# A change to a kernel

A Trainium2 kernel in raw Bass. Each change is traced through the code before it is run; then its result is given, and at the end why.

## The inputs

From the reference program:

~~~python
kernel_name = 'mk_dlrm_tower_d1_rec_r8_ad3c55'
~~~

The reference program's inputs, by name, type and shape:

~~~text
dense_ctx: float32 [2048, 16]
ids: int32 [2048, 39]
tbl_0: float32 [125000, 16]
tbl_1: float32 [1250, 16]
tbl_2: float32 [1250, 16]
tbl_3: float32 [1000, 16]
tbl_4: float32 [12500, 16]
tbl_5: float32 [1250, 16]
tbl_6: float32 [1000, 16]
tbl_7: float32 [125000, 16]
tbl_8: float32 [12500, 16]
tbl_9: float32 [1250, 16]
tbl_10: float32 [12500, 16]
tbl_11: float32 [125000, 16]
tbl_12: float32 [125000, 16]
tbl_13: float32 [12500, 16]
tbl_14: float32 [12500, 16]
tbl_15: float32 [1000, 16]
tbl_16: float32 [125000, 16]
tbl_17: float32 [125000, 16]
tbl_18: float32 [12500, 16]
tbl_19: float32 [125000, 16]
tbl_20: float32 [12500, 16]
tbl_21: float32 [1000, 16]
tbl_22: float32 [125000, 16]
tbl_23: float32 [12500, 16]
tbl_24: float32 [1000, 16]
tbl_25: float32 [1250, 16]
tbl_26: float32 [12500, 16]
tbl_27: float32 [1250, 16]
tbl_28: float32 [125000, 16]
tbl_29: float32 [12500, 16]
tbl_30: float32 [1000, 16]
tbl_31: float32 [12500, 16]
tbl_32: float32 [1250, 16]
tbl_33: float32 [1250, 16]
tbl_34: float32 [1000, 16]
tbl_35: float32 [12500, 16]
tbl_36: float32 [125000, 16]
tbl_37: float32 [1000, 16]
tbl_38: float32 [1000, 16]
W_top1: float32 [272, 512]
b_top1: float32 [512]
W_top2: float32 [512, 256]
b_top2: float32 [256]
W_top3: float32 [256, 1]
L0_rec_w0: float32 [39, 39, 128]
L0_rec_w1: float32 [39, 64, 128]
L0_rec_w2: float32 [39, 64, 128]
L0_rec_b0: float32 [128]
L0_rec_b1: float32 [128]
L0_rec_b2: float32 [128]
~~~

## The kernel

This version passes the check below. Lines that stand in the diff are not repeated here, as marked.

~~~python
from contextlib import ExitStack
import concourse.bass as bass
from concourse import mybir
FP32 = mybir.dt.float32
FP32R = mybir.dt.float32r
I32 = mybir.dt.int32
ALU = mybir.AluOpType
ACT = mybir.ActivationFunctionType
B, F0, D = 2048, 39, 16
S = 128
HALF = S // 2
U1, U2, DENSE = 512, 256, 16
BT = B // 128
DQ = 4
SLOTS = BT * D // DQ
C = DQ * 128
HG, KG = 5, 4
# ... lines 18 to 60 stand in the diff
    if t < 0 or j != SUM_STEP[layer]:
        return None
    c = g - layer - (1 if layer == 2 else 0)
    return c if 0 <= c < SLOTS else None
def sums(t):
# ... lines 66 to 86 stand in the diff
        key = (events, n, j)
        if key not in _known:
            _known[key] = events(PER_IT * n + j)
        return _known[key]
    if isinstance(it, int):
        return at(it)
    assert at(1) > 0
    each = at(2) - at(1)
    assert all(at(n) == at(1) + (n - 1) * each for n in range(2, BT - 1))
    return it * each + (at(1) - each)
# ... lines 97 to 104 stand in the diff
            return ctx.enter_context(nc.sbuf_tensor(name, shape, dt))
        def sem(name):
            return ctx.enter_context(nc.semaphore(name))
        ids_sb = sb("ids_sb", [128, F0], I32)
        emb = sb("emb", [128, F0 * D])
        emb_now = sb("emb_now", [128, 2, F0, D])
        x_t = sb("x_t", [2 * F0, C])
        x_rep = sb("x_rep", [128, 4, HG, C])
        x_rep0 = sb("x_rep0", [128, C])
        x_rot = sb("x_rot", [128, NB0, C])
# ... lines 115 to 143 stand in the diff
        z = [ctx.enter_context(nc.psum_tensor(f"z{n}", [128, C], FP32)) for n in range(3)]
        rep = ctx.enter_context(nc.psum_tensor("rep", [128, 4, C], FP32))
        side = ctx.enter_context(nc.psum_tensor("side", [128, C], FP32))
        stage1 = prod[:, 0:2].rearrange("p r t c -> p (r t c)")[:, 0:KG * HG * S]
        stage2 = prod[:, 2:4].rearrange("p r t c -> p (r t c)")[:, 0:KG * HG * S]
        stage = {1: stage1.rearrange("p (k h s) -> p k h s", k=KG, h=HG),
                 2: stage2.rearrange("p (k h s) -> p k h s", k=KG, h=HG)}
# ... lines 151 to 161 stand in the diff
        ids_in = sem("ids_in")
        gathered = sem("gathered")
        emb_moved = sem("emb_moved")
        x_out = sem("x_out")
# ... lines 166 to 172 stand in the diff
        low_pool = sem("low_pool")
        contracted = sem("contracted")
# ... lines 175 to 181 stand in the diff
        y_free = sem("y_free")
        block = ctx.enter_context(nc.Block())
        def each_iteration(engine, body):
            body(0, range(PER_IT))
# ... lines 186 to 206 stand in the diff
                    rows = scratch[3 * t:3 * t + F0]
                    window = bass.AP(tensor=rows.tensor, offset=rows.offset, ap=[[C, F0], [C, 3], [1, C]])
                    sp.dma_start(x_rot[0:ROWS0, t], window).then_inc(x_in, 16)
# ... lines 210 to 258 stand in the diff
        def _(pool):
            def lookup(f):
                nc.gpsimd.indirect_dma_start(
                    emb[:, f * D:(f + 1) * D], None, tables[f],
# ... lines 263 to 270 stand in the diff
                nc.gpsimd.tensor_tensor(prod_l[:, j % RING, n], prod[:, j % RING, n],
                                        prod_h[:, j % RING, n].bitcast(FP32), ALU.subtract).then_inc(low_pool, 1)
            def add_up(it, j, layer):
                t = absolute(it, j)
                c = column_of(t, layer)
                if c is None:
                    return
                turn = count(sums, it, j)
                pool.wait_ge(layer_read, turn)
                wait(pool, summed, turn - 1)
                nc.gpsimd.tensor_tensor(half_sum[:].rearrange("p a b -> p (a b)"), r[layer][:, 0:256],
                                        r[layer][:, 256:512], ALU.add).then_inc(halved, 1)
                pool.wait_ge(halved, turn)
                if c % 4 == 0:
                    nc.gpsimd.tensor_tensor(acc[layer][:], half_sum[:, 0], half_sum[:, 1], ALU.add).then_inc(summed, 1)
                    return
                nc.gpsimd.tensor_tensor(dim_sum[:], half_sum[:, 0], half_sum[:, 1], ALU.add).then_inc(quartered, 1)
                pool.wait_ge(quartered, count(later_sums, it, j))
# ... lines 289 to 313 stand in the diff
                act.wait_ge(gathered, n * (16 * F0))
                nc.scalar.activation(emb_now[:].rearrange("p a f d -> p a (f d)"),
                                     emb[:].unsqueeze(1).to_broadcast([128, 2, F0 * D]), ACT.Copy).then_inc(emb_moved, 1)
            def x_side(it, n, sides_done):
                wait(act, x_out, n * 16)
                act.wait_ge(side_ready, sides_done)
                nc.scalar.activation(x_t[:], side[0:2 * F0, :], ACT.Copy).then_inc(side_read, 1)
            def top_side(it, n, sides_done):
                act.wait_ge(side_ready, sides_done)
                if n == 0:
                    for m in range(U1 // 128):
                        ins = nc.scalar.activation(h1[:, m], side[:, m * 128:(m + 1) * 128], ACT.Relu,
                                                   bias=bt1_sb[:, m:m + 1])
                elif n == 1:
                    for m in range(U2 // 128):
                        ins = nc.scalar.activation(h2[:, m], side[:, m * 128:(m + 1) * 128], ACT.Relu,
                                                   bias=bt2_sb[:, m:m + 1])
                else:
                    act.wait_ge(y_free, it * 16)
                    ins = nc.scalar.activation(y_sb[:], side[0:1, 0:128], ACT.Copy)
                ins.then_inc(side_read, 1)
            def read_layer(it, j, layer):
                t = absolute(it, j)
# ... lines 337 to 352 stand in the diff
                    g = t // STEPS
                    if j == 3 * STEPS + 1 and (not isinstance(it, int) or it < BT - 1):
# ... lines 355 to 365 stand in the diff
                        nc.scalar.activation(prod_h[:, j % RING, 0:ns], prod[:, j % RING, 0:ns],
                                             ACT.Copy).then_inc(rounded, 1)
            act.wait_ge(w0_sum, 1)
            for i, tile in enumerate(SPLIT0):
                ins = nc.scalar.activation(w0h[:, i], stage0a[:, tile], ACT.Copy)
# ... lines 371 to 377 stand in the diff
            x_side(0, 0, 1)
            each_iteration(act, body)
        @block.vector
        def _(dve):
            def multiply(it, j):
                t = absolute(it, j)
                if not has_chunk(t):
                    return
                g, (layer, first, n, _) = t // STEPS, CHUNKS[j % STEPS]
                dst = prod[:, j % RING, 0:n]
                if layer == 0 and first == 0:
                    dve.wait_ge(x_in, (it * 4 + (g % 4 + 1)) * (16 * X_LOADS))
                if layer == 0:
                    a = x_rep0[:].unsqueeze(1).to_broadcast([128, n, C])
                    b = x_rot[:, first:first + n]
                else:
                    kg, hg = first // HG, first % HG
                    a = x_rep[:, (g - layer) % 4, hg:hg + n]
# ... lines 396 to 434 stand in the diff
            dve.wait_ge(wh_ready, 1)
            for i, tile in enumerate(FULL0):
                nc.vector.tensor_copy(w0f[:, i], stage0a[:, tile])
            for i, tile in enumerate(SPLIT0):
                ins = nc.vector.tensor_tensor(w0l[:, i], stage0a[:, tile], w0h[:, i].bitcast(FP32), ALU.subtract)
# ... lines 440 to 446 stand in the diff
            dve.wait_ge(wl_ready, 3)
            each_iteration(dve, body)
        @block.tensor
        def _(pe):
            def x_side(g, sides_done):
                wait(pe, side_read, sides_done - 1)
                for i in range(DQ):
                    x = emb_now[:, :, :, g % 4 * DQ + i].rearrange("p a f -> p (a f)")
                    ins = nc.tensor.transpose(side[0:2 * F0, i * 128:(i + 1) * 128], x, ident[:])
                ins.then_inc(side_ready, 1)
            def top_side(it, n, sides_done):
# ... lines 458 to 469 stand in the diff
                            ins = nc.tensor.matmul(side[:, m * 128:(m + 1) * 128],
                                                   wt2_sb[:, k, m * 128:(m + 1) * 128], h1[:, k],
                                                   start=(k == 0), stop=(k == U1 // 128 - 1))
                else:
                    for k in range(U2 // 128):
# ... lines 475 to 492 stand in the diff
                    return
                layer, first, n, ns = CHUNKS[j % STEPS]
                k, place = j % STEPS, j % RING
                begin, end = k == FIRST[layer], k == LAST[layer]
                acc_z = z[layer][:]
                if begin:
                    wait(pe, layer_read, count(sums, it, j - k + SUM_STEP[layer] - (0 if layer == 2 else STEPS)))
# ... lines 500 to 506 stand in the diff
                if layer == 0:
# ... lines 508 to 519 stand in the diff
                    if np_ and i == ns - 1:
                        pe.wait_ge(low_pool, count(pool_subs, it, j))
                    ins = nc.tensor.matmul(acc_z, w_high[i], prod_l[:, place, i], start=False,
                                           stop=end and i == ns - 1)
                ins.then_inc(contracted, 1)
# ... lines 525 to 531 stand in the diff
                            pe.wait_ge(emb_moved, it + 2)
# ... lines 533 to 541 stand in the diff
            pe.wait_ge(wl_ready, 3)
            each_iteration(pe, body)
def kernel(**inputs):
    import numpy as np
    import concourse.bacc as bacc
    from concourse.bass_utils import run_bass_kernel_spmd
    def a(name):
        return np.asarray(inputs[name])
    order0 = np.concatenate([np.arange(HALF, S), np.arange(0, HALF)])
# ... lines 551 to 557 stand in the diff
            for h in range(F0):
                k, p = (h + delta) % F0, 3 * h + jj
                if delta <= F0 // 2:
                    w0a[p, tile] = w0[h, k]
                    if delta:
                        w0b[p, tile] = w0[k, h]
    w12 = []
    for name in ("L0_rec_w1", "L0_rec_w2"):
        w = a(name)
# ... lines 567 to 593 stand in the diff
    arrays = {k: np.ascontiguousarray(v) for k, v in arrays.items()}
    nc = bacc.Bacc("TRN2", target_bir_lowering=False, num_devices=1)
    t = {k: nc.dram_tensor(f"in_{k}", v.shape, mybir.dt.from_np(v.dtype), kind="ExternalInput").ap()
# ... lines 597 to 602 stand in the diff
~~~

## The check

Each version is built for the chip and then run in the instruction-level simulator with its race detector on. The run must end, and the outputs must be finite and agree with the reference within bounds. A version can fail by a data race, a semaphore race, a deadlock, NaN or inf, wrong values, a read of memory that it has not written, or a refusal by the build. The simulator fills memory that was never written with NaN and refuses most reads of bytes that still belong to an earlier tile.

## Change 1, to the kernel above

~~~diff
--- before.py
+++ after.py
@@ -18,43 +18,49 @@
 NB0 = 7
 STEPS = 20
 PER_IT = 4 * STEPS
-RING = 4
-LAG = 3
+RING = 5
+LEAD = 3
+COPY_AHEAD = 2
+SPLIT0, FULL0 = (0, 2, 4, 6), (1, 3, 5)
+SPLIT_HG = {1: (0, 1, 3), 2: (0, 1, 3, 4)}
+FULL_HG = {n: tuple(hg for hg in range(HG) if hg not in SPLIT_HG[n]) for n in (1, 2)}
+MAX_SPLIT = 2
+POOL_RESTS = (6, 10, 14, 18)
 CHUNKS = [(0, 0, 2, 1), (0, 2, 2, 1), (0, 4, 2, 1), (0, 6, 1, 1)]
 for _layer in (1, 2):
     for _kg in range(KG):
-        CHUNKS += [(_layer, _kg * HG, 3, 2), (_layer, _kg * HG + 3, 2, 1)]
+        for _hg, _n in ((0, 3), (3, 2)):
+            _split = sum(hg in SPLIT_HG[_layer] for hg in range(_hg, _hg + _n))
+            CHUNKS.append((_layer, _kg * HG + _hg, _n, _split))
 LAST = {0: 3, 1: 11, 2: 19}
 FIRST = {0: 0, 1: 4, 2: 12}
-SPLIT0 = (0, 2, 4, 6)
-FULL0 = (1, 3, 5)
-SPLIT_HG = (0, 1, 3)
-FULL_HG = (2, 4)
-MAX_SPLIT = 2
-SUM_STEP = {0: LAST[0] + LAG + 1, 1: LAST[1] + LAG + 1, 2: LAST[2] + LAG + 1 - STEPS}
-LOOKUP_STEPS = 3 * STEPS
-X_STEP = 3
+SUM_STEP = {0: LAST[0] + RING + 1, 1: LAST[1] + RING + 1, 2: LAST[2] + RING + 1 - STEPS}
+PERIOD_START = -(STEPS - 2)
+LOOKUP_END = 55
+TOP_STEPS = (11, 15, 19)
+TOP_DONE = 2 * STEPS + TOP_STEPS[2]
+X_STEP = 1
 ROWS0 = 3 * F0
 X_ROWS = F0 + 3 * NB0
 X_LOADS = HG + 1 + NB0
-def pool_split(q, j):
-    layer, _, _, ns = CHUNKS[j % STEPS]
-    if layer == 0:
-        return 1
-    if q == 3:
-        return 1
-    return 1 if ns == 1 or j % 4 == 0 else 0
+def pool_split(j):
+    return 0 if j % STEPS in POOL_RESTS else 1
 def has_chunk(t):
     g, layer = t // STEPS, CHUNKS[t % STEPS][0]
     return t >= 0 and layer <= g < SLOTS + layer
 def chunks(t):
     return sum(has_chunk(s) for s in range(t + 1))
-def selections(t):
-    return sum(has_chunk(s) and CHUNKS[s % STEPS][0] > 0 and CHUNKS[s % STEPS][1] % HG == 0 for s in range(t + 1))
+def replica(s):
+    return has_chunk(s) and CHUNKS[s % STEPS][0] > 0 and CHUNKS[s % STEPS][1] % HG == 0
+def replicas(t):
+    return sum(replica(s) for s in range(t + 1))
+def kg_replicas(t, kg):
+    return sum(replica(s) and CHUNKS[s % STEPS][1] // HG == kg for s in range(t + 1))
+replicas_of = [lambda t, kg=kg: kg_replicas(t, kg) for kg in range(KG)]
 def pool_subs(t):
-    return sum(has_chunk(s) and pool_split(s // STEPS % 4, s % STEPS) > 0 for s in range(t + 1))
+    return sum(has_chunk(s) and pool_split(s) > 0 for s in range(t + 1))
 def dve_subs(t):
-    return sum(has_chunk(s) and CHUNKS[s % STEPS][3] > pool_split(s // STEPS % 4, s % STEPS)
+    return sum(has_chunk(s) and CHUNKS[s % STEPS][3] > pool_split(s)
                for s in range(t + 1))
 def column_of(t, layer):
     g, j = t // STEPS, t % STEPS
@@ -66,21 +72,18 @@
     return sum(column_of(s, layer) is not None for s in range(t + 1) for layer in range(3))
 def later_sums(t):
     return sum((column_of(s, layer) or 0) % 4 > 0 for s in range(t + 1) for layer in range(3))
-def lows(t):
-    return sum(column_of(s, layer) is not None for s in range(t + 1) for layer in range(2))
 def side_use(t):
     g, j = t // STEPS, t % STEPS
     if t < 0:
         return None
     if g + 1 < SLOTS and j == X_STEP:
         return "x"
-    if g % 4 == 2 and 1 <= g // 4 <= BT and j in (13, 15, 17):
-        return (j - 13) // 2
+    if g % 4 == 2 and 1 <= g // 4 <= BT and j in TOP_STEPS:
+        return TOP_STEPS.index(j)
     return None
 def sides(t):
     return 1 + sum(side_use(s) is not None for s in range(t + 1))
-TOP_DONE = 2 * STEPS + 17
-N_LOADS = 5 + 4 + 6
+N_LOADS = 5 + len(FULL_HG[1]) + len(FULL_HG[2]) + 5
 _known = {}
 def count(events, it, j):
     def at(n):
@@ -97,8 +100,8 @@
 def wait(engine, sem, value):
     if not isinstance(value, int) or value > 0:
         engine.wait_ge(sem, value)
-def build(nc, ids, tables, dense_t, w0a, w0b, w1, w2, biases, wt1, wt1d, wt2, wt3, bt1, bt2,
-          sel_in, ident_in, out):
+def build(nc, ids, tables, dense_t, w0a, w0b, w1, w2, biases, wt1, wt2, wt3, bt1, bt2,
+          ident_dram, out):
     ctx = ExitStack()
     with ctx:
         def sb(name, shape, dt=FP32):
@@ -115,29 +118,25 @@
         prod = sb("prod", [128, RING, 3, C])
         prod_h = sb("prod_h", [128, RING, MAX_SPLIT, C], FP32R)
         prod_l = sb("prod_l", [128, RING, MAX_SPLIT, C], FP32R)
-        NS = len(SPLIT_HG)
         w0h = sb("w0h", [128, len(SPLIT0), S], FP32R)
         w0l = sb("w0l", [128, len(SPLIT0), S], FP32R)
         w0f = sb("w0f", [128, len(FULL0), S])
-        wh = {n: sb(f"w{n}h", [128, KG, NS, S], FP32R) for n in (1, 2)}
-        wl = {n: sb(f"w{n}l", [128, KG, NS, S], FP32R) for n in (1, 2)}
-        wf = {n: sb(f"w{n}f", [128, KG, HG - NS, S]) for n in (1, 2)}
-        sel = sb("sel", [128, KG, 128], FP32R)
+        wh = {n: sb(f"w{n}h", [128, KG, len(SPLIT_HG[n]), S], FP32R) for n in (1, 2)}
+        wl = {n: sb(f"w{n}l", [128, KG, len(SPLIT_HG[n]), S], FP32R) for n in (1, 2)}
+        wf = {n: sb(f"w{n}f", [128, KG, len(FULL_HG[n]), S]) for n in (1, 2)}
         ident = sb("ident", [128, 128])
         bias = sb("bias", [128, 3])
         r = {n: sb(f"r{n}", [128, C]) for n in range(3)}
-        xk = {n: sb(f"xk{n}", [128, 2, C], FP32R) for n in range(2)}
+        xk_rep = sb("xk_rep", [128, KG, C])
         half_sum = sb("half_sum", [128, 2, 128])
         dim_sum = sb("dim_sum", [128, 128])
         acc = {n: sb(f"acc{n}", [128, 128]) for n in range(3)}
         logits = {n: sb(f"logits{n}", [128, 128]) for n in range(3)}
         wt1_sb = sb("wt1_sb", [128, 3, U1])
-        wt1d_sb = sb("wt1d_sb", [DENSE, U1])
         wt2_sb = sb("wt2_sb", [128, U1 // 128, U2])
         wt3_sb = sb("wt3_sb", [128, U2 // 128])
         bt1_sb = sb("bt1_sb", [128, U1 // 128])
         bt2_sb = sb("bt2_sb", [128, U2 // 128])
-        dense_sb = sb("dense_sb", [DENSE, 128])
         h1 = sb("h1", [128, U1 // 128, 128])
         h2 = sb("h2", [128, U2 // 128, 128])
         y_sb = sb("y_sb", [1, 128])
@@ -151,11 +150,10 @@
         stage0 = x_rep[:, 3].rearrange("p t c -> p (t c)")
         stage0a = stage0[:, 0:NB0 * S].rearrange("p (t s) -> p t s", s=S)
         stage0b = stage0[:, NB0 * S:2 * NB0 * S].rearrange("p (t s) -> p t s", s=S)
-        stage_sel = x_rep[:, 2, 0]
         scratch = nc.dram_tensor("scratch", (X_ROWS, C), FP32, kind="Internal").ap()
-        consts_in = sem("consts_in")
+        scratch_k = {n: nc.dram_tensor(f"scratch_k{n}", (HALF, C), FP32, kind="Internal").ap() for n in range(2)}
+        ident_in = sem("ident_in")
         weights_in = sem("weights_in")
-        sel_ready = sem("sel_ready")
         w0_sum = sem("w0_sum")
         wh_ready = sem("wh_ready")
         wl_ready = sem("wl_ready")
@@ -166,7 +164,7 @@
         x_in = sem("x_in")
         pads = sem("pads")
         dense_in = sem("dense_in")
-        selected = sem("selected")
+        copied = sem("copied")
         multiplied = sem("multiplied")
         rounded = sem("rounded")
         low_dve = sem("low_dve")
@@ -175,7 +173,8 @@
         side_ready = sem("side_ready")
         side_read = sem("side_read")
         layer_read = sem("layer_read")
-        xk_low = sem("xk_low")
+        xk_out = {n: sem(f"xk_out{n}") for n in range(2)}
+        xk_in = [sem(f"xk_in{kg}") for kg in range(KG)]
         summed = sem("summed")
         halved = sem("halved")
         quartered = sem("quartered")
@@ -186,21 +185,20 @@
             with engine.Fori(1, BT - 1) as it:
                 body(it, range(PER_IT))
             body(BT - 1, range(PER_IT))
-            body(BT, range(3 * STEPS))
+            body(BT, range(3 * STEPS + LEAD))
         def absolute(it, j):
             return PER_IT * (it if isinstance(it, int) else 1) + j
         @block.sync
         def _(sp):
             def values(*counts):
                 return [c if isinstance(c, int) else sp.snap(c) for c in counts]
-            def replicate(it, q, g):
-                n = it * 4 + (q + 1)
-                transposed, loaded, products, written = values(
-                    count(sides, it, q * STEPS + X_STEP), n * (16 * X_LOADS),
-                    count(chunks, it, q * STEPS + LAST[0]), n * 16 + 16)
+            def x_to_scratch(it, q):
+                transposed, loaded = values(count(sides, it, q * STEPS + X_STEP), (it * 4 + (q + 1)) * (16 * X_LOADS))
                 sp.wait_ge(side_read, transposed)
                 wait(sp, x_in, loaded)
                 sp.dma_start(scratch, x_t[0:X_ROWS]).then_inc(x_out, 16)
+            def x_replicas(it, q):
+                products, written = values(count(chunks, it, q * STEPS + LAST[0]), (it * 4 + (q + 2)) * 16)
                 wait(sp, multiplied, products)
                 sp.wait_ge(x_out, written)
                 for t in range(NB0):
@@ -210,49 +208,90 @@
                 sp.dma_start(x_rep0[0:ROWS0], scratch[0:F0].unsqueeze(1).to_broadcast([F0, 3, C])).then_inc(x_in, 16)
                 for hg in range(HG):
                     rows = scratch[8 * hg:8 * hg + 8].unsqueeze(0).to_broadcast([16, 8, C])
-                    sp.dma_start(x_rep[:, g, hg], rows).then_inc(x_in, 16)
+                    sp.dma_start(x_rep[:, (q + 1) % 4, hg], rows).then_inc(x_in, 16)
+            def columns_before(it, q, behind):
+                n = it * 4 + (q - behind)
+                return None if isinstance(it, int) and not 0 <= n < SLOTS else n
+            def xk_to_scratch(it, q, layer):
+                if columns_before(it, q, layer) is None:
+                    return
+                read, copies = values(count(sums, it, q * STEPS + SUM_STEP[layer]),
+                                      count(replicas, it, q * STEPS + LAST[layer + 1]))
+                sp.wait_ge(layer_read, read)
+                wait(sp, copied, copies)
+                half = slice(HALF, S) if layer == 0 else slice(0, HALF)
+                sp.dma_start(scratch_k[layer], r[layer][half]).then_inc(xk_out[layer], 16)
+            def xk_replica(it, q, layer, kg):
+                n = columns_before(it, q, layer + 1)
+                if n is None:
+                    return
+                before = FIRST[1] + 2 * kg if layer == 1 else FIRST[2] + 2 * kg - STEPS
+                copies, written = values(count(replicas, it, q * STEPS + before), n * 16 + 16)
+                wait(sp, copied, copies)
+                if kg == 0:
+                    sp.wait_ge(xk_out[layer], written)
+                rows = scratch_k[layer][16 * kg:16 * kg + 16].unsqueeze(1).to_broadcast([16, 8, C])
+                sp.dma_start(xk_rep[:, kg], rows).then_inc(xk_in[kg], 16)
+            def slot(it, q, x=True):
+                xk_replica(it, q, 1, 0)
+                if x:
+                    x_to_scratch(it, q)
+                xk_replica(it, q, 1, 1)
+                if x:
+                    x_replicas(it, q)
+                xk_replica(it, q, 1, 2)
+                xk_replica(it, q, 1, 3)
+                xk_to_scratch(it, q, 0)
+                for kg in range(KG):
+                    xk_replica(it, q + 1, 0, kg)
+                xk_to_scratch(it, q, 1)
             sp.dma_start(ids_sb[:], ids[0:128, :]).then_inc(ids_in, 16)
             sp.dma_start(y_sb[:], dense_t[0:1, 0:128]).then_inc(y_free, 16)
-            sp.dma_start(stage_sel, sel_in).then_inc(consts_in, 16)
-            sp.dma_start(ident[:], ident_in).then_inc(consts_in, 16)
+            sp.dma_start(ident[:], ident_dram).then_inc(ident_in, 16)
             loads = [(stage0a, w0a), (stage0b, w0b),
                      (stage1, w1.rearrange("p k h s -> p (k h s)")), (stage2, w2.rearrange("p k h s -> p (k h s)")),
                      (bias[:], biases)]
             for n, w in ((1, w1), (2, w2)):
-                for i, hg in enumerate(FULL_HG):
+                for i, hg in enumerate(FULL_HG[n]):
                     loads.append((wf[n][:, :, i], w[:, :, hg]))
-            loads += [(wt1_sb[:], wt1), (wt1d_sb[:], wt1d), (wt2_sb[:], wt2), (wt3_sb[:], wt3),
+            loads += [(wt1_sb[:], wt1), (wt2_sb[:], wt2), (wt3_sb[:], wt3),
                       (bt1_sb[:], bt1), (bt2_sb[:], bt2)]
             for dst, src in loads:
                 sp.dma_start(dst, src).then_inc(weights_in, 16)
             assert len(loads) == N_LOADS
-            def next_ids(it):
-                sp.wait_ge(gathered, (it + 1) * (16 * F0))
-                sp.dma_start(ids_sb[:], ids[bass.ds((it + 1) * 128, 128), :]).then_inc(ids_in, 16)
+            def next_ids(n):
+                wait_for, = values(n * (16 * F0) + 16 * F0)
+                sp.wait_ge(gathered, wait_for)
+                sp.dma_start(ids_sb[:], ids[bass.ds((n + 1) * 128, 128), :]).then_inc(ids_in, 16)
             def result(it):
-                sp.wait_ge(side_read, count(sides, it, TOP_DONE - PER_IT))
-                sp.dma_start(dense_sb[:], dense_t[:, bass.ds((it - 1) * 128, 128)]).then_inc(dense_in, 16)
                 sp.wait_ge(side_read, count(sides, it, TOP_DONE))
                 sp.dma_start(out[bass.ds(it - 1, 1), :], y_sb[:]).then_inc(y_free, 16)
+            def dense(it):
+                logits_done, = values(count(sums, it, SUM_STEP[1]))
+                sp.wait_ge(summed, logits_done)
+                sp.dma_start(logits[1][0:DENSE], dense_t[:, bass.ds((it - 1) * 128, 128)]).then_inc(dense_in, 16)
+            def period(n):
+                if not isinstance(n, int) or n < BT - 1:
+                    next_ids(n)
+                for q in range(-1, 3):
+                    slot(n, q)
+                    if q == 1 and (not isinstance(n, int) or n > 0):
+                        dense(n)
+                if not isinstance(n, int) or n > 0:
+                    result(n)
             sp.wait_ge(pads, 1)
-            sp.wait_ge(sel_ready, 1)
             sp.wait_ge(wl_ready, 1)
-            replicate(0, -1, 0)
-            def body(it):
-                last = isinstance(it, int) and it == BT - 1
-                if not last:
-                    next_ids(it)
-                for q in range(3):
-                    replicate(it, q, q + 1)
-                result(it)
-                if not last:
-                    replicate(it, 3, 0)
+            x_to_scratch(0, -1)
+            x_replicas(0, -1)
             next_ids(0)
-            for q in range(4):
-                replicate(0, q, (q + 1) % 4)
-            with sp.Fori(1, BT - 1) as it:
-                body(it)
-            body(BT - 1)
+            for q in range(3):
+                slot(0, q)
+            with sp.Fori(1, BT - 1) as n:
+                period(n)
+            period(BT - 1)
+            slot(BT, -1, False)
+            slot(BT, 0, False)
+            dense(BT)
             result(BT)
             sp.wait_ge(y_free, 16 * (BT + 1))
         @block.gpsimd
@@ -263,8 +302,7 @@
                     bass.IndirectOffsetOnAxis(ids_sb[:, f:f + 1], 0)).then_inc(gathered, 16)
             def low_part(it, j):
                 t = absolute(it, j)
-                q = t // STEPS % 4
-                if not (has_chunk(t) and pool_split(q, j % STEPS)):
+                if not (has_chunk(t) and pool_split(j)):
                     return
                 n = CHUNKS[j % STEPS][3] - 1
                 pool.wait_ge(rounded, count(chunks, it, j))
@@ -289,25 +327,32 @@
                 if c % 4 < 3:
                     ins = nc.gpsimd.tensor_tensor(acc[layer][:], acc[layer][:], dim_sum[:], ALU.add)
                 else:
-                    wait(pool, side_read, count(sides, it, TOP_DONE - (0 if layer == 0 else PER_IT)))
+                    wait(pool, side_read, count(sides, it, TOP_DONE - (0 if j > TOP_DONE else PER_IT)))
                     ins = nc.gpsimd.tensor_tensor(logits[layer][:], acc[layer][:], dim_sum[:], ALU.add)
                 ins.then_inc(summed, 1)
-            def body(it, steps):
+            def period(it, steps):
+                look_up = not isinstance(it, int) or it < BT - 1
+                spread = LOOKUP_END - steps[0]
+                if look_up:
+                    pool.wait_ge(ids_in, (it + 2) * 16)
+                    pool.wait_ge(emb_moved, it + 1)
                 for j in steps:
-                    look_up = j < LOOKUP_STEPS and (not isinstance(it, int) or it < BT - 1)
-                    if j == 0 and look_up:
-                        pool.wait_ge(ids_in, (it + 2) * 16)
-                        pool.wait_ge(emb_moved, it + 1)
                     low_part(it, j)
-                    if look_up:
-                        for f in range(j * F0 // LOOKUP_STEPS, (j + 1) * F0 // LOOKUP_STEPS):
+                    if look_up and j < LOOKUP_END:
+                        i = j - steps[0]
+                        for f in range(i * F0 // spread, (i + 1) * F0 // spread):
                             lookup(f)
                     for layer in range(3):
-                        add_up(it, j, layer)
+                        add_up(it, j - 1, layer)
             pool.wait_ge(ids_in, 16)
             for f in range(F0):
                 lookup(f)
-            each_iteration(pool, body)
+            end = PER_IT + PERIOD_START
+            period(0, range(end))
+            with pool.Fori(1, BT - 1) as it:
+                period(it, range(PERIOD_START, end))
+            period(BT - 1, range(PERIOD_START, PER_IT))
+            period(BT, range(3 * STEPS))
         @block.scalar
         def _(act):
             def move_lookups(n):
@@ -337,16 +382,21 @@
                 c = column_of(t, layer)
                 if c is None:
                     return
-                act.wait_ge(contracted, count(chunks, it, j - LAG - 1))
+                act.wait_ge(contracted, count(chunks, it, j - RING - 1))
                 wait(act, summed, count(sums, it, j - STEPS))
                 if layer < 2:
-                    wait(act, xk_low, count(lows, it, j - STEPS))
-                ins = nc.scalar.activation(r[layer][:], z[layer][:], ACT.Relu, bias=bias[:, layer:layer + 1])
-                if layer < 2:
-                    p = slice(HALF, S) if layer == 0 else slice(0, HALF)
-                    ins = nc.scalar.activation(xk[layer][p, c % 2], z[layer][p, :], ACT.Relu,
-                                               bias=bias[p, layer:layer + 1])
-                ins.then_inc(layer_read, 1)
+                    wait(act, xk_out[layer], (it * 4 + (t // STEPS % 4 - layer)) * 16)
+                nc.scalar.activation(r[layer][:], z[layer][:], ACT.Relu,
+                                     bias=bias[:, layer:layer + 1]).then_inc(layer_read, 1)
+            def copy_replica(it, j):
+                t = absolute(it, j)
+                if not replica(t):
+                    return
+                layer, first, _, _ = CHUNKS[j % STEPS]
+                kg = first // HG
+                act.wait_ge(xk_in[kg], count(replicas_of[kg], it, j) * 16)
+                wait(act, multiplied, count(chunks, it, j - COPY_AHEAD - 1))
+                nc.scalar.activation(rep[:, kg], xk_rep[:, kg], ACT.Copy).then_inc(copied, 1)
             def body(it, steps):
                 for j in steps:
                     t = absolute(it, j)
@@ -355,11 +405,12 @@
                         move_lookups(it + 2)
                     for layer in range(3):
                         read_layer(it, j, layer)
-                    use = side_use(t)
+                    copy_replica(it, j + COPY_AHEAD)
+                    use = side_use(t - LEAD)
                     if use == "x":
-                        x_side(it, it * 4 + (g % 4 + 1), count(sides, it, j))
+                        x_side(it, it * 4 + (g % 4 + 1), count(sides, it, j - LEAD))
                     elif use is not None:
-                        top_side(it, use, count(sides, it, j))
+                        top_side(it, use, count(sides, it, j - LEAD))
                     if has_chunk(t):
                         ns = CHUNKS[j % STEPS][3]
                         act.wait_ge(multiplied, count(chunks, it, j))
@@ -371,7 +422,7 @@
             ins.then_inc(wh_ready, 1)
             act.wait_ge(weights_in, 16 * N_LOADS)
             for n in (1, 2):
-                for i, hg in enumerate(SPLIT_HG):
+                for i, hg in enumerate(SPLIT_HG[n]):
                     ins = nc.scalar.activation(wh[n][:, :, i], stage[n][:, :, hg], ACT.Copy)
                 ins.then_inc(wh_ready, 1)
             move_lookups(1)
@@ -396,39 +447,26 @@
                     b = rep[:, kg].unsqueeze(1).to_broadcast([128, n, C])
                 wait(dve, contracted, count(chunks, it, j - RING))
                 if layer:
-                    dve.wait_ge(selected, count(selections, it, j))
+                    dve.wait_ge(copied, count(replicas, it, j))
                 nc.vector.tensor_tensor(dst, a, b, ALU.mult).then_inc(multiplied, 1)
             def low_part(it, j):
                 t = absolute(it, j)
                 if not has_chunk(t):
                     return
                 ns = CHUNKS[j % STEPS][3]
-                n = ns - pool_split(t // STEPS % 4, j % STEPS)
+                n = ns - pool_split(j)
                 if n == 0:
                     return
                 dve.wait_ge(rounded, count(chunks, it, j))
                 nc.vector.tensor_tensor(prod_l[:, j % RING, 0:n], prod[:, j % RING, 0:n],
                                         prod_h[:, j % RING, 0:n].bitcast(FP32), ALU.subtract).then_inc(low_dve, 1)
-            def xk_low_part(it, j, layer):
-                t = absolute(it, j)
-                c = column_of(t, layer)
-                if c is None:
-                    return
-                hi, lo = (slice(HALF, S), slice(0, HALF)) if layer == 0 else (slice(0, HALF), slice(HALF, S))
-                dve.wait_ge(layer_read, count(sums, it, j))
-                nc.vector.tensor_tensor(xk[layer][lo, c % 2], r[layer][hi], xk[layer][hi, c % 2].bitcast(FP32),
-                                        ALU.subtract).then_inc(xk_low, 1)
             def body(it, steps):
                 for j in steps:
                     multiply(it, j)
                     low_part(it, j - 1)
-                    for layer in range(2):
-                        xk_low_part(it, j, layer)
             for t in (x_rep0[96:128], x_rot[96:128].rearrange("p t c -> p (t c)")):
                 ins = nc.vector.memset(t, 0.0)
             ins.then_inc(pads, 1)
-            dve.wait_ge(consts_in, 32)
-            nc.vector.tensor_copy(sel[:].rearrange("p t s -> p (t s)"), stage_sel).then_inc(sel_ready, 1)
             dve.wait_ge(weights_in, 16 * N_LOADS)
             nc.vector.tensor_tensor(stage0a, stage0a, stage0b, ALU.add).then_inc(w0_sum, 1)
             dve.wait_ge(w0_sum, 1)
@@ -440,7 +478,7 @@
             ins.then_inc(wl_ready, 1)
             for n in (1, 2):
                 dve.wait_ge(wh_ready, n + 1)
-                for i, hg in enumerate(SPLIT_HG):
+                for i, hg in enumerate(SPLIT_HG[n]):
                     ins = nc.vector.tensor_tensor(wl[n][:, :, i], stage[n][:, :, hg], wh[n][:, :, i].bitcast(FP32),
                                                   ALU.subtract)
                 ins.then_inc(wl_ready, 1)
@@ -458,12 +496,11 @@
                 pe.wait_ge(side_read, sides_done - 1)
                 if n == 0:
                     pe.wait_ge(dense_in, it * 16)
-                    pe.wait_ge(summed, count(sums, it, 2 * STEPS + 12))
+                    pe.wait_ge(summed, count(sums, it, 2 * STEPS + SUM_STEP[2]))
                     for m in range(U1 // 128):
                         o, cols = side[:, m * 128:(m + 1) * 128], slice(m * 128, (m + 1) * 128)
                         for n in range(3):
-                            nc.tensor.matmul(o, wt1_sb[:, n, cols], logits[n][:], start=(n == 0), stop=False)
-                        ins = nc.tensor.matmul(o, wt1d_sb[:, cols], dense_sb[:], start=False, stop=True)
+                            ins = nc.tensor.matmul(o, wt1_sb[:, n, cols], logits[n][:], start=(n == 0), stop=(n == 2))
                 elif n == 1:
                     for m in range(U2 // 128):
                         for k in range(U1 // 128):
@@ -475,18 +512,6 @@
                         ins = nc.tensor.matmul(side[0:1, 0:128], wt3_sb[:, k:k + 1], h2[:, k],
                                                start=(k == 0), stop=(k == U2 // 128 - 1))
                 ins.then_inc(side_ready, 1)
-            def select(it, j):
-                t = absolute(it, j)
-                if not has_chunk(t):
-                    return
-                g, (layer, first, n, _) = t // STEPS, CHUNKS[j % STEPS]
-                if layer and first % HG == 0:
-                    kg = first // HG
-                    if kg == 0:
-                        pe.wait_ge(xk_low, count(lows, it, j - j % STEPS - 1))
-                    wait(pe, multiplied, count(chunks, it, j - 2))
-                    nc.tensor.matmul(rep[:, kg], sel[:, kg], xk[layer - 1][:, (g - layer) % 2],
-                                     start=True, stop=True).then_inc(selected, 1)
             def contract(it, j):
                 t = absolute(it, j)
                 if not has_chunk(t):
@@ -500,7 +525,7 @@
                 pe.wait_ge(multiplied, count(chunks, it, j))
                 kg, hg = first // HG, first % HG
                 for i in range(ns, n):
-                    w = w0f[:, FULL0.index(first + i)] if layer == 0 else wf[layer][:, kg, FULL_HG.index(hg + i)]
+                    w = w0f[:, FULL0.index(first + i)] if layer == 0 else wf[layer][:, kg, FULL_HG[layer].index(hg + i)]
                     nc.tensor.matmul(acc_z, w, prod[:, place, i], start=begin and i == ns, stop=False)
                 begin = begin and n == ns
                 pe.wait_ge(rounded, count(chunks, it, j))
@@ -508,12 +533,12 @@
                     w_high = [w0h[:, SPLIT0.index(first + i)] for i in range(ns)]
                     w_low = [w0l[:, SPLIT0.index(first + i)] for i in range(ns)]
                 else:
-                    w_high = [wh[layer][:, kg, SPLIT_HG.index(hg + i)] for i in range(ns)]
-                    w_low = [wl[layer][:, kg, SPLIT_HG.index(hg + i)] for i in range(ns)]
+                    w_high = [wh[layer][:, kg, SPLIT_HG[layer].index(hg + i)] for i in range(ns)]
+                    w_low = [wl[layer][:, kg, SPLIT_HG[layer].index(hg + i)] for i in range(ns)]
                 for i in range(ns):
                     nc.tensor.matmul(acc_z, w_high[i], prod_h[:, place, i], start=begin and i == 0, stop=False)
                     nc.tensor.matmul(acc_z, w_low[i], prod_h[:, place, i], start=False, stop=False)
-                np_ = pool_split(t // STEPS % 4, k)
+                np_ = pool_split(k)
                 if ns > np_:
                     pe.wait_ge(low_dve, count(dve_subs, it, j))
                 for i in range(ns):
@@ -525,7 +550,6 @@
             def body(it, steps):
                 for j in steps:
                     t = absolute(it, j)
-                    select(it, j)
                     use = side_use(t)
                     if use == "x":
                         if j == 3 * STEPS + X_STEP:
@@ -533,9 +557,8 @@
                         x_side(t // STEPS + 1, count(sides, it, j))
                     elif use is not None:
                         top_side(it, use, count(sides, it, j))
-                    contract(it, j - LAG)
-            pe.wait_ge(consts_in, 32)
-            pe.wait_ge(sel_ready, 1)
+                    contract(it, j)
+            pe.wait_ge(ident_in, 16)
             pe.wait_ge(emb_moved, 1)
             x_side(0, 1)
             pe.wait_ge(weights_in, 16 * N_LOADS)
@@ -551,7 +574,6 @@
     w0 = a("L0_rec_w0")[:, :, order0]
     w0a = np.zeros((128, NB0, S), w0.dtype)
     w0b = np.zeros((128, NB0, S), w0.dtype)
-    sel = np.zeros((128, KG, 128), np.float32)
     for tile in range(NB0):
         for jj in range(3):
             delta = 3 * tile + jj
@@ -567,27 +589,22 @@
         padded = np.zeros((HG * 8, HALF, S), w.dtype)
         padded[:F0] = w
         w12.append(padded.reshape(HG, 8, KG, 16, S).transpose(3, 1, 2, 0, 4).reshape(128, KG, HG, S))
-    for p in range(128):
-        for kg in range(KG):
-            k = 16 * kg + p // 8
-            sel[[k, HALF + k], kg, p] = 1
     wt1 = a("W_top1")
     wt1_layers = np.zeros((128, 3, U1), wt1.dtype)
     wt1_layers[:HALF, 0] = wt1[:HALF]
     wt1_layers[HALF:, 1] = wt1[HALF:S]
     wt1_layers[:, 2] = wt1[S:2 * S]
+    wt1_layers[:DENSE, 1] = wt1[2 * S:]
     arrays = {
         "ids": a("ids"),
         "dense_t": a("dense_ctx").T,
         "w0a": w0a, "w0b": w0b, "w1": w12[0], "w2": w12[1],
         "biases": np.stack([a("L0_rec_b0")[order0], a("L0_rec_b1"), a("L0_rec_b2")], axis=1),
         "wt1": wt1_layers,
-        "wt1d": wt1[2 * S:],
         "wt2": a("W_top2").reshape(U1 // 128, 128, U2).transpose(1, 0, 2),
         "wt3": a("W_top3")[:, 0].reshape(U2 // 128, 128).T,
         "bt1": a("b_top1").reshape(U1 // 128, 128).T,
         "bt2": a("b_top2").reshape(U2 // 128, 128).T,
-        "sel": sel.reshape(128, -1),
         "ident": np.eye(128, dtype=np.float32),
     }
     arrays.update({f"tbl_{f}": a(f"tbl_{f}") for f in range(F0)})
@@ -597,6 +614,6 @@
          for k, v in arrays.items()}
     out = nc.dram_tensor("out", (BT, 128), FP32, kind="ExternalOutput").ap()
     build(nc, t["ids"], [t[f"tbl_{f}"] for f in range(F0)], t["dense_t"], t["w0a"], t["w0b"], t["w1"], t["w2"],
-          t["biases"], t["wt1"], t["wt1d"], t["wt2"], t["wt3"], t["bt1"], t["bt2"], t["sel"], t["ident"], out)
+          t["biases"], t["wt1"], t["wt2"], t["wt3"], t["bt1"], t["bt2"], t["ident"], out)
     r = run_bass_kernel_spmd(nc, [{f"in_{k}": v for k, v in arrays.items()}], core_ids=[0])
     return r.results[0]["out"].reshape(B, 1)
~~~

### Trace

1. Hunks in order.
- Constants: `RING` 4→5, `LAG` removed, `LEAD = 3`, `COPY_AHEAD = 2`, per-layer `SPLIT_HG`, `SUM_STEP` = {9, 17, 5}, `TOP_STEPS` 11/15/19, `X_STEP = 1`, new `replicas` and `kg_replicas`.
- `sides`, `N_LOADS`, `build` signature: `wt1d` and `sel` go.
- SBUF: `prod*` grow; `sel`, `xk`, `dense_sb`, `wt1d_sb` go; `xk_rep` is new. DRAM `scratch_k`; semaphores `xk_out`, `xk_in`, `copied`.
- Loop tail: `body(BT, range(3 * STEPS + LEAD))`.
- Sync queue rewritten as `slot`, `period`, and a tail. Dense rows go to `logits[1][0:DENSE]`.
- Pool: periods shifted by `PERIOD_START = -18`, `add_up(it, j - 1, ...)`.
- ACT: `read_layer` waits on `xk_out`; `copy_replica` writes PSUM `rep`.
- DVE: waits on `copied`; `xk_low_part` removed. PE: `select` removed, `contract(it, j)` without lag.
- Host: dense weights folded into `wt1_layers[:DENSE, 1]`.

2. Space. Bytes per partition: ids and emb 156+2496+4992; x buffers 2048+40960+2048+14336; prod 30720+20480+20480; w0 5632; layer 1 weights 16384; layer 2 weights 18432; ident and bias 524; r 6144; `xk_rep` 8192; sums and logits 4608; top weights 6144+4096+32; h1, h2, y 3584. The total is 212488, about 212576 with rounding to 32. The Trainium skill's SBUF page leaves about 208 KiB = 212992. It fits by a few hundred bytes. PSUM is 3+4+1 = 8 banks.

3. Loads: 5+2+1+5 = 13 in `N_LOADS` and in the list. Layer 2's second chunk has n = ns = 2, so the full loop is empty; it is never the beginning chunk (k = 12 has n=3, ns=2). The start flag is kept.

4. Subtractions. In rest steps 6, 10, 14, 18 ns is 2 and DVE does both. Elsewhere Pool does index ns-1 and DVE the rest. PE waits `low_dve` when `ns > np_`, and `low_pool` for the last index. Each low element has one writer and a wait.

5. Ring: `multiply` waits `contracted` through j-5, and 80 is a multiple of 5, so negative j keeps its place. `read_layer` waits for chunk j-6: 9→3, 17→11, 5→-1 (step 19 before). These are the `LAST` chunks.

6. Pool periods. `period(0, range(62))` ends with `low_part` 61 and `add_up` 60; the next begins with -18 (62) and -19 (61). Nothing is skipped. For layer 0's logits at j=69, seen as -11, `j > TOP_DONE` is false and the wait takes `TOP_DONE - PER_IT`, the same event. In the last peeled period j=69 takes `TOP_DONE`. Both forms order the write after PE's read.

7. Dense rows. Layer 1's logits are written when c%4 = 3, at g%4 = 0, step 17. `dense(it)` waits `summed` through `SUM_STEP[1]`, then the DMA overwrites rows 0 to 15. PE waits `dense_in` at `it * 16`, and there is one DMA per it from 1. `wt1_layers[:DENSE, 1]` matches. Closed.

8. `side`. PE uses it at 1, 11, 15, 19; ACT reads at 4, 14, 18, 22. PE at step 21 waits for ACT's step 22, which needs `multiplied` through 21, hence `contracted` through 16, already issued. No cycle. ACT's last read is at j=62, inside `range(63)`.

9. `rep`. ACT copies at step s for s+2, after `multiplied` through s-1. Its bank `kg` was last used eight steps before the new use, at s-6 and s-5. DVE waits `copied` through j. The PSUM page's bank conflict is avoided, since the previous reader has finished.

10. `xk_rep` and `scratch_k`, middle trip, slot g. `xk_replica(q, 1, kg)` waits until ACT has copied layer 1's replica kg of this slot (step 4+2kg), then loads column g-2 for layer 2. `xk_to_scratch(q, 0)` waits `layer_read` at 9 and `copied` through 11, and then writes column g. `xk_replica(q+1, 0, kg)` waits `copied` through 12+2kg and loads column g for layer 1 in slot g+1. `xk_to_scratch(q, 1)` stores column g-1. ACT's overwrite of `r` waits `xk_out[layer]` for all c earlier stores. Steady state is ordered.

11. First trips: at slot 0, layer 0 is stored (n=0) and loaded for slot 1; n<0 returns None. At slot 2, layer 1's column 0 is loaded (n = 2-2 = 0) for layer 2's first chunk. The counts agree.

12. Last trips: does the sync queue serve every replica? `period(BT - 1)` runs q = -1..2, slots 59 to 62. The tail is `slot(BT, -1, False)` (slot 63) and `slot(BT, 0, False)` (slot 64), then `dense(BT)` and `result(BT)`.
In slot 64, `xk_replica(BT, 0, 1, kg)` has n = 64+(0-2) = 62. `xk_to_scratch(BT, 0, 1)` has n = 63 and writes column 63 to `scratch_k[1]`. The load of column 63 would be `xk_replica(BT, 1, 1, kg)`, with n = 64+(1-2) = 63, valid under `0 <= n < SLOTS`. Only a slot call with q=1 makes it, and none is printed. `xk_replica(BT, 1, 0, kg)`, which slot 64 does call, has n = 64 and returns.

13. Is that load needed? `has_chunk` accepts layer 2 for `2 <= g < 66`, so slot 65 (it = BT, j = 32..39) has layer 2 chunks. `copy_replica(BT, 32)` runs at ACT step 30, and `replica(1312)` is true. It waits `xk_in[0]` at `count(replicas_of[0]) * 16`. Kg 0 has 64 layer 1 and 64 layer 2 replicas, 128 in all, so the value is 2048.
Increments: layer 0 sources n = 0..63 give 64; layer 1 sources n = 0..62, slots 2 to 64, give 63. That is 127*16 = 2032, and nothing else increments `xk_in[0]`.

14. Consequence. ACT stays at step 30 of the last body. Chunk 1310 and later are not rounded, DVE waits for `copied`, PE waits for `multiplied`. Sync is in `result(BT)`, waiting `side_read` for `TOP_DONE`, which ACT would raise at step 62. `dense(BT)` waits for the sum at step 17, already reached. No engine can raise 2032 to 2048.

15. Weighing. Space is tight but fits, and the steady-state orders close, `rep` and the dense rows included. The missing slot-65 loads leave a wait short by 16 on every schedule. No earlier race was found. The forecast is a hang near the end of the run, in the epilogue.

Verdict before the run: it deadlocks (chance of passing: 4 in 100).

### Result

The version deadlocked.

~~~text
DeadlockException: Deadlock detected!
simulate(): machine quiescent with 28 timeline(s) still parked — deadlock:
  core 0 I-1906: parked on SemWait { wait: SyncWait { sync_type: semaphore, id: 114, ant_name: Some("rounded"), wait_mode: sem_ge_imm, wait_value: Some(1273), wait_reg: None }, receive_overhead_ns: 35 }
  core 0 I-3139: parked on SemWait { wait: SyncWait { sync_type: semaphore, id: 123, ant_name: Some("xk_in0"), wait_mode: sem_ge_imm, wait_value: Some(2048), wait_reg: None }, receive_overhead_ns: 4 }
  core 0 I-4392: parked on SemWait { wait: SyncWait { sync_type: semaphore, id: 112, ant_name: Some("copied"), wait_mode: sem_ge_imm, wait_value: Some(509), wait_reg: None }, receive_overhead_ns: 7 }
  core 0 I-7086: parked on SemWait { wait: SyncWait { sync_type: semaphore, id: 113, ant_name: Some("multiplied"), wait_mode: sem_ge_imm, wait_value: Some(1273), wait_reg: None }, receive_overhead_ns: 29 }
[cut]
~~~

## Trying a fix

Step 13 found this fault: `xk_in0` parks at 2048, four replicas short of `copied` 512, so 509 never comes, nor does 1273 on `multiplied` and `rounded`. A repair must issue column 63's four `xk_replica` loads; a q=1 tail slot does so for every `kg`.

~~~diff
--- before.py
+++ after.py
@@ -292,4 +292,5 @@
             slot(BT, -1, False)
             slot(BT, 0, False)
+            slot(BT, 1, False)
             dense(BT)
             result(BT)
~~~

The added slot issues four loads with n = 63, bringing each `xk_in` to 2048. Its other calls have n = 64 or 65 and return. It waits for `copied` through slot 64 and `xk_out[1]` at 1024, both reachable before ACT's step 30, so no cycle appears. No space is added. The remaining risk is a fault hidden in the last sums or the final top pass, which the first run never reached; those counts close on paper. Chance of passing: 90 in 100.

The patched version passed the check.

The pass confirms that the four `xk_in` counts now reach 2048 and that the simulator met no cycle or second fault in the last sums or the final top pass; the patched version was not run on a chip. The patch cures the fault. It gives up no overlap and no part of the change, and no other printed place needs mending.

## Why change 1 failed

The deciding rule comes from the code's own counts: a wait above the total of all increments never ends. `has_chunk` accepts layer 2 one slot past the last one that the tail served. Before the change PE's `select` built `rep` under `has_chunk` itself, so its producer could not stop short. A chip would hang too, since nothing else raises `xk_in[0]`.

The trace in hindsight. The verdict was right. Steps 12 and 13 decided it.

Step 9 is false in general: "Its bank `kg` was last used eight steps before the new use, at s-6 and s-5". That holds for a layer 2 replica. For layer 1 the previous use is twelve steps back, at s-10 and s-9. The conclusion stands, as the wait covers both.

Step 14 is false in "Chunk 1310 and later are not rounded": 1310 holds no chunk, and the first one unrounded is 1312.

The pass of the patched version supports the closed space and steady-state checks in the simulator.

To carry over. When a software pipeline's producer queue is rewritten with a hand-peeled tail, compare the last slot the consumers accept with the last slot the tail serves, and check that the total increments reach the largest wait.
